# Reordering the feed-forward tail: all x groups quantised before the hidden groups, sign and magnitude split into separate ScalarE steps, finer interleaving on every engine

A Trainium2 kernel in raw Bass, reviewed for correctness before it was run.

## The reference

~~~python
import numpy as np
import jax
import jax.numpy as jnp
def _softmax(x, axis=-1):
    return jax.nn.softmax(x, axis=axis)
def _gelu(x):
    return jax.nn.gelu(x, approximate=True)
def _silu(x):
    return jax.nn.silu(x)
def _sigmoid(x):
    return jax.nn.sigmoid(x)
def _layernorm(x, axis=-1, eps=1e-05):
    m = jnp.mean(x, axis=axis, keepdims=True)
    v = jnp.var(x, axis=axis, keepdims=True)
    return (x - m) / jnp.sqrt(v + eps)
def _scatter_add(tgt, idx, src, axis=0):
    return tgt.at[idx].add(src)
def _segment_sum(src, seg, n):
    return jax.ops.segment_sum(src, seg, n)
kernel_name = 'mk_seq_preln_d1_jaxref_r8_5925ab'
def setup_inputs(seed: int=0):
    np.random.seed(seed)
    _w = jnp.asarray
    def _L0_attn_setup():
        import jax, jax.numpy as jnp
        import numpy as np
        DIM = 128
        HEADS = 16
        DIM_HEAD = 64
        INNER = HEADS * DIM_HEAD
        key = jax.random.key(seed)
        kx, kqkv, kwo, kbo = jax.random.split(key, 4)
        x = jax.random.normal(kx, (4, 256, DIM), dtype=jnp.float32)
        w_qkv = jax.random.normal(kqkv, (DIM, 3 * INNER), dtype=jnp.float32) * (1.0 / np.sqrt(DIM))
        w_out = jax.random.normal(kwo, (INNER, DIM), dtype=jnp.float32) * (1.0 / np.sqrt(INNER))
        b_out = jax.random.normal(kbo, (DIM,), dtype=jnp.float32) * 0.01
        return {'x': x, 'w_qkv': w_qkv, 'w_out': w_out, 'b_out': b_out}
    _L0_attn_in = _L0_attn_setup()
    def _L0_ffn_setup():
        import jax, jax.numpy as jnp
        import numpy as np
        BLOCK = 16
        _GRID = jnp.array([0.0, 0.5, 1.0, 1.5, 2.0, 3.0, 4.0, 6.0], dtype=jnp.float32)
        _MID = jnp.array([0.25, 0.75, 1.25, 1.75, 2.5, 3.5, 5.0], dtype=jnp.float32)
        def fp4_quant_dequant(x):
            shape = x.shape
            xb = x.reshape(shape[:-1] + (shape[-1] // BLOCK, BLOCK))
            scale = jnp.max(jnp.abs(xb), axis=-1, keepdims=True) / 6.0
            scale = jnp.maximum(scale, jnp.float32(1e-12))
            xn = xb / scale
            idx = jnp.searchsorted(_MID, jnp.abs(xn))
            q = _GRID[idx] * jnp.sign(xn) * scale
            return q.reshape(shape)
        def fp4_linear(x, w):
            xq = fp4_quant_dequant(x)
            wq = fp4_quant_dequant(w)
            return jnp.einsum('bsk,nk->bsn', xq, wq)
        key = jax.random.key(seed)
        k1, k2, k3, k4 = jax.random.split(key, 4)
        H, I = (128, 352)
        x = jax.random.normal(k1, (4, 512, H), dtype=jnp.float32)
        w_gate = jax.random.normal(k2, (I, H), dtype=jnp.float32) * 0.02
        w_up = jax.random.normal(k3, (I, H), dtype=jnp.float32) * 0.02
        w_down = jax.random.normal(k4, (H, I), dtype=jnp.float32) * 0.02
        return {'x': x, 'w_gate': w_gate, 'w_up': w_up, 'w_down': w_down}
    _L0_ffn_in = _L0_ffn_setup()
    _d = {'L0_attn_x': _L0_attn_in['x'], 'L0_attn_w_qkv': _L0_attn_in['w_qkv'], 'L0_attn_w_out': _L0_attn_in['w_out'], 'L0_attn_b_out': _L0_attn_in['b_out'], 'L0_ffn_w_gate': _L0_ffn_in['w_gate'], 'L0_ffn_w_up': _L0_ffn_in['w_up'], 'L0_ffn_w_down': _L0_ffn_in['w_down']}
    _x0 = _d['L0_attn_x']
    _d['L0_attn_x'] = jax.random.normal(jax.random.fold_in(jax.random.key(seed), 1), (1, 2048, 128), dtype=_x0.dtype)
    del _x0
    return _d
def reference(L0_attn_x, L0_attn_w_qkv, L0_attn_w_out, L0_attn_b_out, L0_ffn_w_gate, L0_ffn_w_up, L0_ffn_w_down):
    def _L0_attn_ref(x, w_qkv, w_out, b_out):
        import jax, jax.numpy as jnp
        import numpy as np
        DIM = 128
        HEADS = 16
        DIM_HEAD = 64
        INNER = HEADS * DIM_HEAD
        b, n, _ = x.shape
        scale = 1.0 / np.sqrt(DIM_HEAD)
        qkv = x @ w_qkv
        q, k, v = jnp.split(qkv, 3, axis=-1)
        reshape = lambda z: z.reshape(b, n, HEADS, DIM_HEAD).transpose(0, 2, 1, 3)
        q, k, v = (reshape(q), reshape(k), reshape(v))
        sim = jnp.einsum('bhid,bhjd->bhij', q, k) * scale
        attn = jax.nn.softmax(sim, axis=-1)
        out = jnp.einsum('bhij,bhjd->bhid', attn, v)
        out = out.transpose(0, 2, 1, 3).reshape(b, n, INNER)
        return out @ w_out + b_out
    def _L0_ffn_ref(x, w_gate, w_up, w_down):
        import jax, jax.numpy as jnp
        import numpy as np
        BLOCK = 16
        _GRID = jnp.array([0.0, 0.5, 1.0, 1.5, 2.0, 3.0, 4.0, 6.0], dtype=jnp.float32)
        _MID = jnp.array([0.25, 0.75, 1.25, 1.75, 2.5, 3.5, 5.0], dtype=jnp.float32)
        def fp4_quant_dequant(x):
            shape = x.shape
            xb = x.reshape(shape[:-1] + (shape[-1] // BLOCK, BLOCK))
            scale = jnp.max(jnp.abs(xb), axis=-1, keepdims=True) / 6.0
            scale = jnp.maximum(scale, jnp.float32(1e-12))
            xn = xb / scale
            idx = jnp.searchsorted(_MID, jnp.abs(xn))
            q = _GRID[idx] * jnp.sign(xn) * scale
            return q.reshape(shape)
        def fp4_linear(x, w):
            xq = fp4_quant_dequant(x)
            wq = fp4_quant_dequant(w)
            return jnp.einsum('bsk,nk->bsn', xq, wq)
        gate = fp4_linear(x, w_gate)
        y = fp4_linear(x, w_up)
        h = jax.nn.silu(gate) * y
        return fp4_linear(h, w_down)
    x = L0_attn_x
    x = x + _L0_attn_ref(_layernorm(x, axis=-1), L0_attn_w_qkv, L0_attn_w_out, L0_attn_b_out)
    x = x + _L0_ffn_ref(_layernorm(x, axis=-1), L0_ffn_w_gate, L0_ffn_w_up, L0_ffn_w_down)
    return x
_drawn_inputs = setup_inputs
def setup_inputs(seed=0):
    import zlib
    import numpy as np
    out = dict(_drawn_inputs(seed))
    spreads = {}
    factors = {'L0_attn_b_out': 5.528,
     'L0_ffn_w_gate': 5.535,
     'L0_ffn_w_up': 5.282,
     'L0_ffn_w_down': 5.296}
    for name, (base, spread) in spreads.items():
        noise = np.random.default_rng([zlib.crc32(name.encode()), seed]).standard_normal(out[name].shape)
        drawn = base * np.exp(spread * noise) if base else spread * noise
        out[name] = jnp.asarray(drawn.astype(out[name].dtype))
    for name, factor in factors.items():
        out[name] = (out[name] * factor).astype(out[name].dtype)
    return out
~~~

## The kernel before

This version passed the check below.

Parts that the change does not touch are left out, as marked.

~~~python
from contextlib import ExitStack
import numpy as np
import concourse.bass as bass
from concourse import mybir
F32 = mybir.dt.float32
F32R = mybir.dt.float32r
BF16 = mybir.dt.bfloat16
I32 = mybir.dt.int32
ACT = mybir.ActivationFunctionType
ALU = mybir.AluOpType
AX = mybir.AxisListType
P = 128
N = 2048
DIM = 128
HEADS = 16
DH = 64
FF = 352
BLOCK = 16
EPS = 1e-5
SCALE = DH ** -0.5
PAIRS = HEADS // 2
QC = 512
CHUNKS = N // QC
TQ = QC // P
STEPS = N // P
BODY = 2 * CHUNKS
UNITS = PAIRS * CHUNKS
ITERS = UNITS // BODY
SLOTS = CHUNKS * 2 * TQ
SLOTS_AT = [2, 3, 2, 2, 2, 2, 2, 3, 2, 3, 2, 2, 2, 3, 0, 0]
P_BUFS = 4
Q_BUFS = 4
POOL_TILES = 13
POOL_ADDS = POOL_TILES - 1
DVE_ADDS = STEPS - POOL_TILES - 1
DEN_AT, K_AT, PROJ_AT, V_AT, Q_AT = 1, 5, 9, 8, 10
MISC_AT = {DEN_AT: "den", K_AT: "K", PROJ_AT: "proj", V_AT: "V", Q_AT: "Q"}
START = 1
WEIGHTS_AT = {6: {K_AT: "gate", V_AT: "up"}, 7: {K_AT: "down"}}
PRO_KQ = CHUNKS + 2
FF_TILES = [(0, 128), (128, 128), (256, 96)]
GROUPS = N // (TQ * P)
PRO_MM = [("Q", 0), ("K", 0), ("K", 1), ("max", 0), ("K", 2), ("max", 1), ("K", 3), ("Q", 1), ("V", 0),
          ("max", 2), ("V", 1), ("V", 2), ("max", 3), ("V", 3)]
PRO_BANK = {("Q", 0): 7, ("Q", 1): 6} | {(name, c): c for name in "KV" for c in range(CHUNKS)}
PRO_MADE = [step for step in PRO_MM if step[0] != "max"]
PRO_HI = [("Q", 0), ("K", 0), ("K", 1), ("K", 2), ("K", 3), ("Q", 1)]
PRO_LO = [("K", 0), ("K", 1), ("K", 2), ("K", 3), ("Q", 0), ("Q", 1)]
WX = 6 * DIM + FF
QUANTS = [("w", 0), ("x", 0), ("x", 1), ("x", 2), ("h", 0), ("x", 3), ("h", 1), ("h", 2), ("h", 3)]
EARLY = 4
PE_ORDER = ([("T", 0), ("gu", 0), ("gu", 1), ("proj", 0), ("gu", 2), ("gu", 3), ("T", 1), ("T", 2)]
            + [("gu", k) for k in range(4, 8)] + [("down", 0)] + [("gu", k) for k in range(8, 12)]
            + [("T", 3)] + [("gu", k) for k in range(12, 16)] + [("down", 1), ("down", 2), ("down", 3)])
ACT_ORDER = ([("T", 0)] + [("silu", k) for k in range(4)] + [("T", 1), ("T", 2), ("abs", 4), ("silu", 4),
             ("silu", 5), ("abs", 5), ("silu", 6), ("silu", 7), ("abs", 6), ("ht", 0)]
             + [("silu", k) for k in range(8, 12)] + [("T", 3), ("abs", 7)]
             + [("silu", k) for k in range(12, 16)] + [("abs", 8), ("ht", 1), ("ht", 2), ("ht", 3)])
FINISH_AFTER = {6: 0, 7: 1, 8: 2}
SPLIT = 2.0 ** 22 + 1
BELOW = 1 - 2.0 ** -24
def skipped(name, w, last):
    return last and ((name in ("K", "V") and w >= CHUNKS) or (name == "Q" and w >= BODY - 2))
def misc_at(w, last):
    uses = {j: name for j, name in MISC_AT.items() if not skipped(name, w, last)}
    if last:
        uses |= WEIGHTS_AT.get(w, {})
    return dict(sorted(uses.items()))
def misc_no(it, w, name, last):
    order = [(v, n) for v in range(BODY) for n in misc_at(v, last).values()]
    if last:
        order += [(BODY, "den"), (BODY, "proj")]
    return it * (BODY * len(MISC_AT)) + order.index((w, name))
def misc_before(it, w, last):
    return it * (BODY * len(MISC_AT)) + sum(len(misc_at(v, last)) for v in range(w))
def kq_no(it, w, name, last):
    order = [(v, n) for v in range(BODY) for n in ("K", "Q") if not skipped(n, v, last)]
    return it * (BODY * 2) + PRO_KQ + order.index((w, name)) + 1
def block_kernel(nc, x_in, w_qkv, w_out, b_out, w_gate, w_up, w_down, out):
    ctx = ExitStack()
    with ctx:
        def sb(name, shape, dt=F32, stack=ctx):
            return stack.enter_context(nc.sbuf_tensor(name, shape, dt))
        def sem(name):
            return ctx.enter_context(nc.semaphore(name))
# ... lines 86 to 90 left out
        wx = sb("wx", [P, WX])
        wgu_t = sb("wgu_t", [P, 2 * FF])
        wd_t = sb("wd_t", [P, 3, DIM])
        stats = sb("stats", [P, N // P, 6])
        mv = sb("mv", [P, N // P, 2])
        root = sb("root", [P, 3, N // P])
        amax = sb("amax", [P, TQ * FF // BLOCK])
        bscale = sb("bscale", [P, 3, TQ * FF // BLOCK])
        binv = sb("binv", [P, 3, TQ * FF // BLOCK])
        attn = ExitStack()
        kk, vv = [], []
# ... lines 102 to 122 left out
        NX, NH = TQ * DIM, TQ * FF
# ... lines 124 to 136 left out
        s_ps = ctx.enter_context(nc.psum_tensor("s_ps", [P, 2, 2, QC], F32))
        mx_ps = ctx.enter_context(nc.psum_tensor("mx_ps", [P, 2, QC], F32))
        o_ps = ctx.enter_context(nc.psum_tensor("o_ps", [P, QC], F32))
        misc_ps = ctx.enter_context(nc.psum_tensor("misc_ps", [P, QC], F32))
        banks = [s_ps[:, 0, 0, :], s_ps[:, 0, 1, :], s_ps[:, 1, 0, :], s_ps[:, 1, 1, :],
                 mx_ps[:, 0, :], mx_ps[:, 1, :], o_ps[:, :], misc_ps[:, :]]
        x_loaded = [sem(f"x_loaded{i}") for i in range(GROUPS)]
        ffw_loaded = sem("ffw_loaded")
        bias_loaded = sem("bias_loaded")
# ... lines 146 to 169 left out
        o_copied = sem("o_copied")
        o_normed = sem("o_normed")
        misc_ready = sem("misc_ready")
        misc_free = sem("misc_free")
        hi_done = sem("hi_done")
        mx_ready = sem("mx_ready")
        mx_free = sem("mx_free")
        negmax_ready = sem("negmax_ready")
        maxrow_mm = sem("maxrow_mm")
        maxrow_ready = sem("maxrow_ready")
        f_scale = sem("f_scale")
        f_div = sem("f_div")
        f_abs = sem("f_abs")
        f_grid = sem("f_grid")
        f_quant = sem("f_quant")
        f_xt = sem("f_xt")
        f_xt_copied = sem("f_xt_copied")
        f_gu = sem("f_gu")
        f_silu = sem("f_silu")
        f_h = sem("f_h")
        f_ht = sem("f_ht")
        f_ht_copied = sem("f_ht_copied")
        f_down = sem("f_down")
        f_out = sem("f_out")
        stored = sem("stored")
        x_rows = x_in[0].rearrange("(t p) d -> p t d", p=P)
# ... lines 196 to 215 left out
        def each_block(a, n):
            return a.unsqueeze(2).to_broadcast([P, n, BLOCK])
        def quantised(n):
            kind, g = QUANTS[n]
            if kind == "w":
                return wx[:, :], wx[:, :], WX
            if kind == "x":
                return fx[:, :], xq[:, g * NX:(g + 1) * NX], NX
            return hh[:, g % 2, :], hq[:, g % 2, :], NH
        def buf(n):
            return n % 2 if n >= EARLY else 0
        def before(n):
            return max((m for m in range(n) if buf(m) == buf(n)), default=None)
        def v_quarter(v, c):
# ... lines 230 to 232 left out
        def _(sp):
# ... lines 234 to 241 left out
            def body(it, last):
                for w in range(BODY):
                    pair = it * 2 + w // CHUNKS
                    if w % CHUNKS == 0 and not (last and w >= CHUNKS):
                        sp.wait_ge(misc_ready, misc_no(it, w, "proj", last) + 1)
                        sp.dma_start(wo[1 - par(w)][:, :], w_out[bass.ds((pair + 1) * P, P), :]) \
                            .then_inc(wo_loaded[1 - par(w)], 16)
# ... lines 249 to 256 left out
            for g in range(GROUPS):
                sp.wait_ge(f_out, g + 1)
                sp.dma_start(out_rows[:, g * TQ:(g + 1) * TQ, :], y[:, g * TQ:(g + 1) * TQ, :]) \
                    .then_inc(stored, 16)
            sp.wait_ge(stored, 16 * GROUPS)
        @block.gpsimd
        def _(pool):
# ... lines 264 to 291 left out
            pool.sem_inc(pool_adds, START)
            def over_scale(n):
                src, _dst, width = quantised(n)
                nb = width // BLOCK
                pool.wait_ge(f_scale, n + 1)
                if before(n) is not None:
                    pool.wait_ge(f_grid, before(n) + 1)
                pool.tensor_tensor(by_block(scaled[buf(n)][:, 0:width]), by_block(src),
                                   each_block(binv[:, n % 3, 0:nb], nb), ALU.mult).then_inc(f_div, 1)
            def times_scale(n):
                kind, g = QUANTS[n]
                _src, dst, width = quantised(n)
                nb = width // BLOCK
                pool.wait_ge(f_grid, n + 1)
                if kind == "h" and g >= 2:
                    pool.wait_ge(f_ht, TQ * (g - 1))
                pool.tensor_tensor(by_block(dst), by_block(grid[buf(n)][:, 0:width]),
                                   each_block(bscale[:, n % 3, 0:nb], nb), ALU.mult).then_inc(f_quant, 1)
            def body(it, last):
                for w in range(BODY):
                    acc = acc_pool[:, w % 2, :, :]
                    for j in range(1, POOL_TILES):
                        if j == 1:
                            pool.wait_ge(den_acc, after(it, 1, w))
                        else:
                            pool.wait_ge(pool_adds, after(it, POOL_ADDS, w, j - 1))
                        pool.wait_ge(p_ready, after(it, STEPS, w, j + 1))
                        first = probs[:, 0, :, :] if j == 1 else acc
                        pool.tensor_tensor(acc, first, probs[:, j % P_BUFS, :, :], ALU.add) \
                            .then_inc(pool_adds, 1)
                        if last and w > CHUNKS and j == 9:
                            times_scale(w - CHUNKS - 1)
                    if last and w >= CHUNKS:
                        over_scale(w - CHUNKS)
            with pool.Fori(0, ITERS - 1) as it:
                body(it, False)
            body(ITERS - 1, True)
            for n in range(EARLY, len(QUANTS)):
                over_scale(n)
                times_scale(n - 1)
            times_scale(len(QUANTS) - 1)
        @block.scalar
        def _(act):
            def k_high(k, c, ps, h):
                return act.activation(k[0:DH, h, :, c * QC:(c + 1) * QC],
                                      ps[DH * h:DH * (h + 1), :].unsqueeze(1).to_broadcast([DH, 2, QC]), ACT.Copy)
            def q_high(q, ps, h, half):
                return act.activation(q[DH * half:DH * (half + 1), h, :], ps[DH * h:DH * (h + 1), :], ACT.Copy)
            def max_row(buf, count):
                act.wait_ge(maxrow_mm, count)
                act.activation(q2[buf][DH:DH + 1, :, :], mx_ps[DH:DH + 1, :, :], ACT.Copy).then_inc(maxrow_ready, 1)
            def split_weights(i, loaded):
                act.wait_ge(wqkv_loaded, loaded)
                act.activation(wqkv_hi[i][:, :, :], wqkv[:, :, :], ACT.Copy).then_inc(wqkv_high, 1)
            act.wait_ge(const_ready, 2)
            act.activation(ident_r[:, :], ident[:, :], ACT.Copy).then_inc(ident_r_ready, 1)
            split_weights(0, 16)
            for g in range(CHUNKS):
                act.wait_ge(xt_ready, g + 1)
                act.activation(xhat_hi[:, g * QC:(g + 1) * QC], banks[g], ACT.Copy).then_inc(xt_high, 1)
            for name, c in PRO_MADE:
                act.wait_ge(pro_mm, PRO_MADE.index((name, c)) + 1)
                ps = banks[PRO_BANK[name, c]]
                if name == "K":
                    k_high(kk[0], c, ps, 0)
                    k_high(kk[0], c, ps, 1).then_inc(hi_done, 1)
                elif name == "Q":
                    for h in range(2):
                        for half in range(2):
                            ins = q_high(q1[c], ps, h, half)
                    ins.then_inc(hi_done, 1)
                else:
                    act.activation(v_quarter(vv[0], c), ps, ACT.Copy).then_inc(pro_v, 1)
                if (name, c) == ("K", 3):
                    split_weights(1, 32)
            act.wait_ge(zeros_ready, 4 + Q_BUFS)
            act.sem_inc(p_ready, START)
            act.sem_inc(o_copied, START)
            max_row(0, 1)
            def size_and_sign(n):
                width = quantised(n)[2]
                act.wait_ge(f_div, n + 1)
                act.activation(sign[buf(n)][:, 0:width], scaled[buf(n)][:, 0:width], ACT.Sign)
                act.activation(scaled[buf(n)][:, 0:width], scaled[buf(n)][:, 0:width], ACT.Abs, scale=BELOW) \
                    .then_inc(f_abs, 1)
            def weights_t(name):
                if name == "down":
                    for i, (_, rows) in enumerate(FF_TILES):
                        ins = act.activation(wd_t[0:rows, i, :], misc_ps[0:rows, i * DIM:(i + 1) * DIM], ACT.Copy)
                else:
                    at0 = 0 if name == "gate" else FF
                    ins = act.activation(wgu_t[:, at0:at0 + FF], misc_ps[:, 0:FF], ACT.Copy)
                ins.then_inc(misc_free, 1)
            def body(it, last):
                for w in range(BODY):
                    for j in range(STEPS):
                        act.wait_ge(s_ready, at(it, STEPS, w, j + 1))
                        act.wait_ge(pv_done, at(it, STEPS, w, j + 1))
                        act.wait_ge(*pool_free(it, w, j))
                        act.activation(probs[:, j % P_BUFS, :, :], s_ps[:, j % 2, :, :], ACT.Exp, scale=SCALE) \
                            .then_inc(p_ready, 1)
                        if last and j - 1 in WEIGHTS_AT.get(w, {}):
                            name = WEIGHTS_AT[w][j - 1]
                            act.wait_ge(misc_ready, misc_no(it, w, name, last) + 1)
                            weights_t(name)
                        if last and w > CHUNKS and j == 2:
                            size_and_sign(w - CHUNKS - 1)
                        if w % CHUNKS == 2 and j == 2 and not last:
                            act.wait_ge(misc_ready, misc_no(it, w - 1, "Q", last) + 1)
                            split_weights(par(w), it * 32 + (w // CHUNKS + 3) * 16)
                        if j in (K_AT + 1, K_AT + 2) and not skipped("K", w, last):
                            act.wait_ge(misc_ready, misc_no(it, w, "K", last) + 1)
                            ins = k_high(kk[1 - par(w)], w % CHUNKS, misc_ps[:, :], j - K_AT - 1)
                            if j == K_AT + 2:
                                ins.then_inc(hi_done, 1)
                        if j == V_AT + 1 and not skipped("V", w, last):
                            act.wait_ge(misc_ready, misc_no(it, w, "V", last) + 1)
                            act.activation(v_quarter(vv[1 - par(w)], w % CHUNKS), misc_ps[:, :], ACT.Copy) \
                                .then_inc(misc_free, 1)
                        if Q_AT < j <= Q_AT + 4 and not skipped("Q", w, last):
                            act.wait_ge(misc_ready, misc_no(it, w, "Q", last) + 1)
                            ins = q_high(q1[(w + 2) % Q_BUFS], misc_ps[:, :], (j - Q_AT - 1) // 2, (j - Q_AT - 1) % 2)
                            if j == Q_AT + 4:
                                ins.then_inc(hi_done, 1)
                    if not (last and w == BODY - 1):
                        max_row((w + 1) % Q_BUFS, at(it, 1, w, 2))
                    act.wait_ge(pv_done, at(it, STEPS, w, STEPS + P_BUFS))
                    act.wait_ge(o_normed, after(it, 1, w))
                    act.activation(o_raw[:, w % 2, :], o_ps[:, :], ACT.Copy).then_inc(o_copied, 1)
            with act.Fori(0, ITERS - 1) as it:
                body(it, False)
            body(ITERS - 1, True)
            size_and_sign(EARLY - 1)
            for what, n in ACT_ORDER:
                if what == "abs":
                    size_and_sign(n)
                elif what == "T":
                    act.wait_ge(f_xt, n + 1)
                    act.activation(xq_t[:, n * NX:(n + 1) * NX], banks[4], ACT.Copy).then_inc(f_xt_copied, 1)
                elif what == "silu":
                    act.wait_ge(f_gu, n + 1)
                    if n >= 2:
                        act.wait_ge(f_h, n - 1)
                    act.activation(silu[:, n % 2, :], banks[2 * (n % 2)][:, 0:FF], ACT.Silu).then_inc(f_silu, 1)
                else:
                    for k in range(TQ * n, TQ * (n + 1)):
                        act.wait_ge(f_ht, k + 1)
                        if k >= 2:
                            act.wait_ge(f_down, k - 1)
                        for i, (_, rows) in enumerate(FF_TILES):
                            ins = act.activation(hq_t[0:rows, k % 2, i, :],
                                                 banks[5 + k % 2][0:rows, i * P:(i + 1) * P], ACT.Copy)
                        ins.then_inc(f_ht_copied, 1)
        @block.vector
        def _(dve):
            step = [0]
            def inc(ins):
                step[0] += 1
                ins.then_inc(dve_step, 1)
            def settle():
                dve.wait_ge(dve_step, step[0])
            def moments(tiles):
                for t in tiles:
                    inc(dve.bn_stats(stats[:, t, :], y[:, t, :]))
                settle()
# ... lines 457 to 459 left out
                inc(dve.tensor_scalar(root[:, 0, tiles[0]:tiles[-1] + 1], mv[:, tiles[0]:tiles[-1] + 1, 1],
                                      EPS, None, ALU.add))
            def inverse_root(tiles):
                v, r, a = (root[:, i, tiles[0]:tiles[-1] + 1] for i in range(3))
                settle()
                inc(dve.tensor_scalar(a.bitcast(I32), v.bitcast(I32), 1, None, ALU.logical_shift_right))
                settle()
                inc(dve.tensor_scalar(r.bitcast(I32), a.bitcast(I32), -1.0, float(0x5F3759DF), ALU.mult, ALU.add))
                for _ in range(3):
                    settle()
                    inc(dve.scalar_tensor_tensor(a, v, -0.5, r, ALU.mult, ALU.mult))
                    settle()
                    inc(dve.tensor_tensor(a, a, r, ALU.mult))
                    settle()
                    inc(dve.scalar_tensor_tensor(r, a, 1.5, r, ALU.add, ALU.mult))
            def normalised(tiles, dst, ready=None):
                settle()
                for i, t in enumerate(tiles):
                    ins = dve.tensor_scalar(dst[:, i * DIM:(i + 1) * DIM], y[:, t, :], mv[:, t, 0:1],
                                            root[:, 1, t:t + 1], ALU.subtract, ALU.mult)
                    if ready is None:
                        inc(ins)
                    else:
                        ins.then_inc(ready, 1)
            def grid_step(n, k):
                width = quantised(n)[2]
                a, c, g = scaled[buf(n)][:, 0:width], split[buf(n)][:, 0:width], grid[buf(n)][:, 0:width]
                if k == 0:
                    dve.wait_ge(f_abs, n + 1)
                    inc(dve.tensor_scalar(c, a, SPLIT, SPLIT, ALU.mult, ALU.max))
                elif k == 1:
                    settle()
                    inc(dve.tensor_tensor(a, c, a, ALU.subtract))
                elif k == 2:
                    settle()
                    if before(n) is not None:
                        dve.wait_ge(f_quant, before(n) + 1)
                    inc(dve.tensor_tensor(g, c, a, ALU.subtract))
                else:
                    settle()
                    dve.tensor_tensor(g, g, sign[buf(n)][:, 0:width], ALU.mult).then_inc(f_grid, 1)
            def grid_value(n):
                for k in range(4):
                    grid_step(n, k)
            def block_scales(n):
                src, _dst, width = quantised(n)
                nb, b = width // BLOCK, n % 3
                if n >= 3:
                    dve.wait_ge(f_quant, n - 2)
                settle()
                inc(dve.tensor_reduce(amax[:, 0:nb], by_block(src), AX.X, ALU.max, apply_absolute_value=True))
                settle()
                inc(dve.tensor_scalar(bscale[:, b, 0:nb], amax[:, 0:nb], 1.0 / 6.0, 1e-12, ALU.mult, ALU.max))
                settle()
                dve.reciprocal(binv[:, b, 0:nb], bscale[:, b, 0:nb]).then_inc(f_scale, 1)
            def quant_x(g):
                tiles = range(g * TQ, (g + 1) * TQ)
                moments(tiles)
                inverse_root(tiles)
                normalised(tiles, fx)
                block_scales(QUANTS.index(("x", g)))
            def k_low(k, c, ps, h):
                cols = slice(c * QC, (c + 1) * QC)
                return dve.tensor_tensor(k[DH:P, h, 0, cols], ps[DH * h:DH * (h + 1), :],
                                         k[0:DH, h, 0, cols].bitcast(F32), ALU.subtract)
            def q_low(buf, ps, h):
                return dve.tensor_tensor(q2[buf][0:DH, h, :], ps[DH * h:DH * (h + 1), :],
                                         q1[buf][0:DH, h, :].bitcast(F32), ALU.subtract)
            def max_slot(n, count):
                dve.wait_ge(mx_ready, count)
# ... lines 530 to 540 left out
            def normalise(it, w, last):
                dve.wait_ge(misc_free, misc_no(it, w, "den", last) + START + 1)
                dve.wait_ge(o_copied, after(it, 1, w))
                dve.tensor_tensor(o_norm[:, :], o_raw[:, (w - 1) % 2, :], rden[:, :], ALU.mult).then_inc(o_normed, 1)
            def add_projection(it, w, last):
                c = (w - 1) % CHUNKS
                yc = y[:, c * TQ:(c + 1) * TQ, :]
                dve.wait_ge(misc_ready, misc_no(it, w, "proj", last) + 1)
                dve.tensor_tensor(yc, yc, misc_ps[:, :].rearrange("p (t d) -> p t d", t=TQ), ALU.add) \
                    .then_inc(misc_free, 1)
# ... lines 551 to 568 left out
            for name, c in PRO_LO:
                dve.wait_ge(hi_done, PRO_HI.index((name, c)) + 1)
                for h in range(2):
                    if name == "K":
# ... lines 573 to 585 left out
            def body(it, last):
                for w in range(BODY):
                    ahead = not (last and w == BODY - 1)
                    sums = acc_dve[:, w % 2, :, :]
                    for j in range(STEPS):
# ... lines 591 to 609 left out
                        for n in slots[2:]:
                            max_slot(n, at(it, SLOTS, w + 1, n + 1))
                        if w % CHUNKS == 2 and j == 3 and not last:
                            split_weights(par(w), it * 2 + w // CHUNKS + 3)
                        if last and w == CHUNKS and j == PROJ_AT + 3:
                            dve.wait_ge(ffw_loaded, 80)
                            block_scales(0)
                        if last and w > CHUNKS:
                            tiles = range((w - CHUNKS - 1) * TQ, (w - CHUNKS) * TQ)
                            if 3 <= j <= 6:
                                grid_step(w - CHUNKS - 1, j - 3)
                            if j == PROJ_AT + 1:
                                dve.wait_ge(misc_free, misc_no(it, w, "proj", last) + START + 1)
                                moments(tiles)
                            if j == PROJ_AT + 2:
# ... lines 625 to 627 left out
                            if j == PROJ_AT + 4:
                                block_scales(w - CHUNKS)
                        if j == POOL_TILES + 1:
                            dve.wait_ge(p_ready, after(it, STEPS, w, j + 1))
# ... lines 632 to 634 left out
                            dve.wait_ge(p_ready, after(it, STEPS, w, j + 1))
                            dve.wait_ge(dve_adds, at(it, DVE_ADDS, w, j - POOL_TILES - 1 + DVE_ADDS))
                            dve.tensor_tensor(sums, sums, probs[:, j % P_BUFS, :, :], ALU.add).then_inc(dve_adds, 1)
                    dve.wait_ge(pool_adds, after(it, POOL_ADDS, w, POOL_ADDS))
                    dve.wait_ge(dve_adds, at(it, DVE_ADDS, w, 2 * DVE_ADDS))
                    dve.tensor_tensor(sums, sums, acc_pool[:, w % 2, :, :], ALU.add).then_inc(den_acc, 1)
            with dve.Fori(0, ITERS - 1) as it:
                body(it, False)
            body(ITERS - 1, True)
            for t in range(TQ):
                invert(ITERS - 1, BODY, True, t)
            normalise(ITERS - 1, BODY, True)
            def hidden(g):
                for k in range(TQ * g, TQ * (g + 1)):
                    dve.wait_ge(f_silu, k + 1)
                    dve.tensor_tensor(hh[:, g % 2, (k % TQ) * FF:(k % TQ + 1) * FF], silu[:, k % 2, :],
                                      banks[2 * (k % 2) + 1][:, 0:FF], ALU.mult).then_inc(f_h, 1)
                dve.wait_ge(f_h, TQ * (g + 1))
                block_scales(QUANTS.index(("h", g)))
            def finish(g):
                yg = y[:, g * TQ:(g + 1) * TQ, :]
                dve.wait_ge(f_down, TQ * (g + 1))
                dve.tensor_tensor(yg, yg, banks[7].rearrange("p (t d) -> p t d", t=TQ), ALU.add).then_inc(f_out, 1)
            grid_value(EARLY - 1)
            hidden(0)
            add_projection(ITERS - 1, BODY, True)
            dve.wait_ge(misc_free, misc_no(ITERS - 1, BODY, "proj", True) + START + 1)
            for n in range(EARLY + 1, len(QUANTS) + 1):
                if n < len(QUANTS):
                    kind, g = QUANTS[n]
                    quant_x(g) if kind == "x" else hidden(g)
                grid_value(n - 1)
                if n - 1 in FINISH_AFTER:
                    finish(FINISH_AFTER[n - 1])
            finish(GROUPS - 1)
        @block.tensor
        def _(pe):
            def project(ps, i, part, c):
                cols = slice(c * QC, (c + 1) * QC)
                pe.matmul(ps, wqkv_hi[i][:, part, :], xhat_hi[:, cols], start=True, stop=False)
                pe.matmul(ps, wqkv_lo[i][:, part, :], xhat_hi[:, cols], start=False, stop=False)
                return pe.matmul(ps, wqkv_hi[i][:, part, :], xhat_lo[:, cols], start=False, stop=True)
            def project_v(ps, i, c):
                for t in range(TQ):
                    rows = slice((c * TQ + t) * P, (c * TQ + t + 1) * P)
                    dst = ps[:, t * P:(t + 1) * P]
                    pe.matmul(dst, xhat_hi[:, rows], wqkv_hi[i][:, 2, :], start=True, stop=False)
                    pe.matmul(dst, xhat_hi[:, rows], wqkv_lo[i][:, 2, :], start=False, stop=False)
                    ins = pe.matmul(dst, xhat_lo[:, rows], wqkv_hi[i][:, 2, :], start=False, stop=True)
                return ins
            def scores(buf, k, q, j, maximum=None, between=lambda: None):
                keys = slice(j * P, (j + 1) * P)
                for h in range(2):
                    pe.matmul(s_ps[:, buf, h, :], k[:, h, 0, keys], q1[q][:, h, :], start=True, stop=False)
                if maximum is not None:
                    pe.wait_ge(maxrow_ready, maximum)
                between()
                for h in range(2):
                    ins = pe.matmul(s_ps[:, buf, h, :], k[:, h, 1, keys], q2[q][:, h, :], start=False, stop=True)
                return ins
            def max_scores(n, k, q):
# ... lines 696 to 704 left out
            for g in range(CHUNKS):
                pe.wait_ge(xhat_ready, TQ * (g + 1))
                for t in range(TQ):
                    row = (g * TQ + t) * DIM
                    ins = pe.transpose(banks[g][:, t * P:(t + 1) * P], xhat[:, row:row + DIM], ident[:, :])
                ins.then_inc(xt_ready, 1)
            pe.wait_ge(wqkv_split, 1)
            for name, c in PRO_MM:
# ... lines 713 to 724 left out
                else:
                    project(ps, 0, 0 if name == "Q" else 1, c).then_inc(pro_mm, 1)
            pe.wait_ge(ident_r_ready, 1)
            pe.wait_ge(negmax_ready, 1)
# ... lines 729 to 731 left out
            scores(0, kk[0], 0, 0, 1).then_inc(s_ready, 1)
            pe.wait_ge(pro_lo, len(PRO_LO))
            pe.sem_inc(pv_done, P_BUFS)
            def misc(name, it, w, last):
# ... lines 736 to 750 left out
                elif name in ("gate", "up"):
                    pe.wait_ge(f_quant, 1)
                    for i, (row, rows) in enumerate(FF_TILES):
                        col = (i if name == "gate" else 3 + i) * DIM
# ... lines 755 to 776 left out
            def body(it, last):
                for w in range(BODY):
                    ahead = not (last and w == BODY - 1)
                    pe.wait_ge(misc_free, misc_before(it, w, last) + START)
                    for j in range(STEPS):
# ... lines 782 to 800 left out
                        if j == STEPS - 2 and ahead:
                            pe.wait_ge(negmax_ready, at(it, 1, w, 2))
                            max_rows().then_inc(maxrow_mm, 1)
                        if j == STEPS - 1 and ahead:
                            pe.wait_ge(p_ready, after(it, STEPS, w, j))
                            scores(0, kk[par(w + 1)], (w + 1) % Q_BUFS, 0, at(it, 1, w, 2)).then_inc(s_ready, 1)
# ... lines 807 to 810 left out
            def transpose_h(k, g):
                if k >= 2:
                    pe.wait_ge(f_ht_copied, k - 1)
                for i, (col, rows) in enumerate(FF_TILES):
                    start = (k % TQ) * FF + col
                    ins = pe.transpose(banks[5 + k % 2][0:rows, i * P:(i + 1) * P], hq[:, g % 2, start:start + rows],
                                       ident[:, :])
                ins.then_inc(f_ht, 1)
            def down(k):
                pe.wait_ge(f_ht_copied, k + 1)
                for i, (_, rows) in enumerate(FF_TILES):
                    ins = pe.matmul(banks[7][:, (k % TQ) * DIM:(k % TQ + 1) * DIM], hq_t[0:rows, k % 2, i, :],
                                    wd_t[0:rows, i, :], start=(i == 0), stop=(i == len(FF_TILES) - 1))
                ins.then_inc(f_down, 1)
            for what, n in PE_ORDER:
                if what == "T":
                    pe.wait_ge(f_quant, QUANTS.index(("x", n)) + 1)
                    if n:
                        pe.wait_ge(f_xt_copied, n)
                    for t in range(TQ):
                        row = (n * TQ + t) * DIM
                        ins = pe.transpose(banks[4][:, t * P:(t + 1) * P], xq[:, row:row + DIM], ident[:, :])
                    ins.then_inc(f_xt, 1)
                elif what == "gu":
                    pe.wait_ge(f_xt_copied, n // TQ + 1)
                    if n >= 2:
                        pe.wait_ge(f_h, n - 1)
                    for i in range(2):
                        ins = pe.matmul(banks[2 * (n % 2) + i][:, 0:FF], xq_t[:, n * P:(n + 1) * P],
                                        wgu_t[:, i * FF:(i + 1) * FF], start=True, stop=True)
                    ins.then_inc(f_gu, 1)
                elif what == "proj":
                    misc("proj", ITERS - 1, BODY, True)
                else:
                    pe.wait_ge(f_quant, QUANTS.index(("h", n)) + 1)
                    if n == 0:
                        pe.wait_ge(misc_free, misc_no(ITERS - 1, BODY, "proj", True) + START + 1)
                    else:
                        pe.wait_ge(f_out, n)
                    transpose_h(TQ * n, n)
                    for k in range(TQ * n, TQ * (n + 1)):
                        if k + 1 < TQ * (n + 1):
                            transpose_h(k + 1, n)
                        down(k)
_INS = ["L0_attn_x", "L0_attn_w_qkv", "L0_attn_w_out", "L0_attn_b_out", "L0_ffn_w_gate", "L0_ffn_w_up",
        "L0_ffn_w_down"]
def kernel(**inputs):
    import concourse.bacc as bacc
    from concourse.bass_utils import run_bass_kernel_spmd
    nc = bacc.Bacc("TRN2", target_bir_lowering=False, num_devices=1)
    arrays, args = {}, []
    for name in _INS:
        a = np.ascontiguousarray(inputs[name])
        arrays[f"in_{name}"] = a
        args.append(nc.dram_tensor(f"in_{name}", a.shape, mybir.dt.from_np(a.dtype), kind="ExternalInput").ap())
    out = nc.dram_tensor("out", (1, N, DIM), F32, kind="ExternalOutput").ap()
# ... lines 867 to 869 left out
~~~

## The change

The feed-forward tail is rescheduled so that the last x group is quantised before any hidden group, and gate/up matmuls, SiLU, quantisation, transposes and down projections interleave per 128-row tile. The sign of a value is now taken straight from the unscaled source, so ScalarE can compute it while GpSimd is still dividing by the block scale; a new semaphore `f_sign` publishes it. VectorE spreads the four grid steps of an earlier quantisation between the hidden products, and GpSimd follows an explicit `POOL_ORDER`. The aim is to shorten the tail by keeping all four compute engines busy.

~~~diff
--- before.py
+++ after.py
@@ -46,18 +46,20 @@
 PRO_MADE = [step for step in PRO_MM if step[0] != "max"]
 PRO_HI = [("Q", 0), ("K", 0), ("K", 1), ("K", 2), ("K", 3), ("Q", 1)]
 PRO_LO = [("K", 0), ("K", 1), ("K", 2), ("K", 3), ("Q", 0), ("Q", 1)]
 WX = 6 * DIM + FF
-QUANTS = [("w", 0), ("x", 0), ("x", 1), ("x", 2), ("h", 0), ("x", 3), ("h", 1), ("h", 2), ("h", 3)]
+QUANTS = [("w", 0), ("x", 0), ("x", 1), ("x", 2), ("x", 3), ("h", 0), ("h", 1), ("h", 2), ("h", 3)]
 EARLY = 4
-PE_ORDER = ([("T", 0), ("gu", 0), ("gu", 1), ("proj", 0), ("gu", 2), ("gu", 3), ("T", 1), ("T", 2)]
-            + [("gu", k) for k in range(4, 8)] + [("down", 0)] + [("gu", k) for k in range(8, 12)]
-            + [("T", 3)] + [("gu", k) for k in range(12, 16)] + [("down", 1), ("down", 2), ("down", 3)])
-ACT_ORDER = ([("T", 0)] + [("silu", k) for k in range(4)] + [("T", 1), ("T", 2), ("abs", 4), ("silu", 4),
-             ("silu", 5), ("abs", 5), ("silu", 6), ("silu", 7), ("abs", 6), ("ht", 0)]
-             + [("silu", k) for k in range(8, 12)] + [("T", 3), ("abs", 7)]
-             + [("silu", k) for k in range(12, 16)] + [("abs", 8), ("ht", 1), ("ht", 2), ("ht", 3)])
-FINISH_AFTER = {6: 0, 7: 1, 8: 2}
+PE_ORDER = ([("T", 0), ("T", 1), ("gu", 0), ("gu", 1), ("proj", 0), ("T", 2)] + [("gu", k) for k in range(2, 12)]
+            + [("T", 3), ("gu", 12), ("gu", 13), ("ht", 0), ("gu", 14), ("ht", 1), ("down", 0), ("gu", 15)]
+            + [step for k in range(2, 16) for step in (("ht", k), ("down", k - 1))] + [("down", 15)])
+ACT_ORDER = ([("T", 0), ("T", 1), ("silu", 0), ("silu", 1), ("T", 2), ("sign", 4), ("abs", 4)]
+             + [("silu", k) for k in range(2, 6)] + [("sign", 5), ("silu", 6), ("abs", 5), ("silu", 7)]
+             + [("silu", 8), ("silu", 9), ("sign", 6), ("silu", 10), ("abs", 6), ("silu", 11)]
+             + [("T", 3), ("silu", 12), ("silu", 13), ("ht", 0), ("sign", 7), ("silu", 14), ("ht", 1), ("silu", 15)]
+             + [("abs", 7), ("ht", 2), ("sign", 8), ("ht", 3), ("abs", 8)] + [("ht", k) for k in range(4, 16)])
+POOL_ORDER = [("times", 3), ("over", 4), ("over", 5), ("times", 4), ("over", 6), ("times", 5), ("over", 7),
+              ("times", 6), ("over", 8), ("times", 7), ("times", 8)]
 SPLIT = 2.0 ** 22 + 1
 BELOW = 1 - 2.0 ** -24
 def skipped(name, w, last):
     return last and ((name in ("K", "V") and w >= CHUNKS) or (name == "Q" and w >= BODY - 2))
@@ -178,8 +180,9 @@
         maxrow_mm = sem("maxrow_mm")
         maxrow_ready = sem("maxrow_ready")
         f_scale = sem("f_scale")
         f_div = sem("f_div")
+        f_sign = sem("f_sign")
         f_abs = sem("f_abs")
         f_grid = sem("f_grid")
         f_quant = sem("f_quant")
         f_xt = sem("f_xt")
@@ -325,12 +328,10 @@
                         over_scale(w - CHUNKS)
             with pool.Fori(0, ITERS - 1) as it:
                 body(it, False)
             body(ITERS - 1, True)
-            for n in range(EARLY, len(QUANTS)):
-                over_scale(n)
-                times_scale(n - 1)
-            times_scale(len(QUANTS) - 1)
+            for what, n in POOL_ORDER:
+                over_scale(n) if what == "over" else times_scale(n)
         @block.scalar
         def _(act):
             def k_high(k, c, ps, h):
                 return act.activation(k[0:DH, h, :, c * QC:(c + 1) * QC],
@@ -367,12 +368,17 @@
             act.wait_ge(zeros_ready, 4 + Q_BUFS)
             act.sem_inc(p_ready, START)
             act.sem_inc(o_copied, START)
             max_row(0, 1)
-            def size_and_sign(n):
+            def signs(n):
+                src, _dst, width = quantised(n)
+                act.wait_ge(f_scale, n + 1)
+                if before(n) is not None:
+                    act.wait_ge(f_grid, before(n) + 1)
+                act.activation(sign[buf(n)][:, 0:width], src, ACT.Sign).then_inc(f_sign, 1)
+            def sizes(n):
                 width = quantised(n)[2]
                 act.wait_ge(f_div, n + 1)
-                act.activation(sign[buf(n)][:, 0:width], scaled[buf(n)][:, 0:width], ACT.Sign)
                 act.activation(scaled[buf(n)][:, 0:width], scaled[buf(n)][:, 0:width], ACT.Abs, scale=BELOW) \
                     .then_inc(f_abs, 1)
             def weights_t(name):
                 if name == "down":
@@ -394,9 +400,10 @@
                             name = WEIGHTS_AT[w][j - 1]
                             act.wait_ge(misc_ready, misc_no(it, w, name, last) + 1)
                             weights_t(name)
                         if last and w > CHUNKS and j == 2:
-                            size_and_sign(w - CHUNKS - 1)
+                            signs(w - CHUNKS - 1)
+                            sizes(w - CHUNKS - 1)
                         if w % CHUNKS == 2 and j == 2 and not last:
                             act.wait_ge(misc_ready, misc_no(it, w - 1, "Q", last) + 1)
                             split_weights(par(w), it * 32 + (w // CHUNKS + 3) * 16)
                         if j in (K_AT + 1, K_AT + 2) and not skipped("K", w, last):
@@ -420,12 +427,15 @@
                     act.activation(o_raw[:, w % 2, :], o_ps[:, :], ACT.Copy).then_inc(o_copied, 1)
             with act.Fori(0, ITERS - 1) as it:
                 body(it, False)
             body(ITERS - 1, True)
-            size_and_sign(EARLY - 1)
+            signs(EARLY - 1)
+            sizes(EARLY - 1)
             for what, n in ACT_ORDER:
-                if what == "abs":
-                    size_and_sign(n)
+                if what == "sign":
+                    signs(n)
+                elif what == "abs":
+                    sizes(n)
                 elif what == "T":
                     act.wait_ge(f_xt, n + 1)
                     act.activation(xq_t[:, n * NX:(n + 1) * NX], banks[4], ACT.Copy).then_inc(f_xt_copied, 1)
                 elif what == "silu":
@@ -433,16 +443,15 @@
                     if n >= 2:
                         act.wait_ge(f_h, n - 1)
                     act.activation(silu[:, n % 2, :], banks[2 * (n % 2)][:, 0:FF], ACT.Silu).then_inc(f_silu, 1)
                 else:
-                    for k in range(TQ * n, TQ * (n + 1)):
-                        act.wait_ge(f_ht, k + 1)
-                        if k >= 2:
-                            act.wait_ge(f_down, k - 1)
-                        for i, (_, rows) in enumerate(FF_TILES):
-                            ins = act.activation(hq_t[0:rows, k % 2, i, :],
-                                                 banks[5 + k % 2][0:rows, i * P:(i + 1) * P], ACT.Copy)
-                        ins.then_inc(f_ht_copied, 1)
+                    act.wait_ge(f_ht, n + 1)
+                    if n >= 2:
+                        act.wait_ge(f_down, n - 1)
+                    for i, (_, rows) in enumerate(FF_TILES):
+                        ins = act.activation(hq_t[0:rows, n % 2, i, :],
+                                             banks[5 + n % 2][0:rows, i * P:(i + 1) * P], ACT.Copy)
+                    ins.then_inc(f_ht_copied, 1)
         @block.vector
         def _(dve):
             step = [0]
             def inc(ins):
@@ -496,8 +505,9 @@
                         dve.wait_ge(f_quant, before(n) + 1)
                     inc(dve.tensor_tensor(g, c, a, ALU.subtract))
                 else:
                     settle()
+                    dve.wait_ge(f_sign, n + 1)
                     dve.tensor_tensor(g, g, sign[buf(n)][:, 0:width], ALU.mult).then_inc(f_grid, 1)
             def grid_value(n):
                 for k in range(4):
                     grid_step(n, k)
@@ -643,31 +653,38 @@
             body(ITERS - 1, True)
             for t in range(TQ):
                 invert(ITERS - 1, BODY, True, t)
             normalise(ITERS - 1, BODY, True)
-            def hidden(g):
-                for k in range(TQ * g, TQ * (g + 1)):
-                    dve.wait_ge(f_silu, k + 1)
-                    dve.tensor_tensor(hh[:, g % 2, (k % TQ) * FF:(k % TQ + 1) * FF], silu[:, k % 2, :],
-                                      banks[2 * (k % 2) + 1][:, 0:FF], ALU.mult).then_inc(f_h, 1)
-                dve.wait_ge(f_h, TQ * (g + 1))
-                block_scales(QUANTS.index(("h", g)))
+            def hidden(k):
+                g = k // TQ
+                if g >= 2 and k % TQ == 0:
+                    dve.wait_ge(f_div, QUANTS.index(("h", g - 2)) + 1)
+                    dve.wait_ge(f_sign, QUANTS.index(("h", g - 2)) + 1)
+                dve.wait_ge(f_silu, k + 1)
+                dve.tensor_tensor(hh[:, g % 2, (k % TQ) * FF:(k % TQ + 1) * FF], silu[:, k % 2, :],
+                                  banks[2 * (k % 2) + 1][:, 0:FF], ALU.mult).then_inc(f_h, 1)
             def finish(g):
                 yg = y[:, g * TQ:(g + 1) * TQ, :]
                 dve.wait_ge(f_down, TQ * (g + 1))
                 dve.tensor_tensor(yg, yg, banks[7].rearrange("p (t d) -> p t d", t=TQ), ALU.add).then_inc(f_out, 1)
             grid_value(EARLY - 1)
-            hidden(0)
             add_projection(ITERS - 1, BODY, True)
             dve.wait_ge(misc_free, misc_no(ITERS - 1, BODY, "proj", True) + START + 1)
-            for n in range(EARLY + 1, len(QUANTS) + 1):
-                if n < len(QUANTS):
-                    kind, g = QUANTS[n]
-                    quant_x(g) if kind == "x" else hidden(g)
-                grid_value(n - 1)
-                if n - 1 in FINISH_AFTER:
-                    finish(FINISH_AFTER[n - 1])
-            finish(GROUPS - 1)
+            quant_x(GROUPS - 1)
+            for g in range(GROUPS):
+                h = QUANTS.index(("h", g))
+                for k in range(TQ):
+                    hidden(TQ * g + k)
+                    if g:
+                        grid_step(h - 2, k)
+                dve.wait_ge(f_h, TQ * (g + 1))
+                block_scales(h)
+            finish(0)
+            grid_value(h - 1)
+            finish(1)
+            grid_value(h)
+            finish(2)
+            finish(3)
         @block.tensor
         def _(pe):
             def project(ps, i, part, c):
                 cols = slice(c * QC, (c + 1) * QC)
@@ -840,19 +857,17 @@
                                         wgu_t[:, i * FF:(i + 1) * FF], start=True, stop=True)
                     ins.then_inc(f_gu, 1)
                 elif what == "proj":
                     misc("proj", ITERS - 1, BODY, True)
+                elif what == "ht":
+                    pe.wait_ge(f_quant, QUANTS.index(("h", n // TQ)) + 1)
+                    transpose_h(n, n // TQ)
                 else:
-                    pe.wait_ge(f_quant, QUANTS.index(("h", n)) + 1)
                     if n == 0:
                         pe.wait_ge(misc_free, misc_no(ITERS - 1, BODY, "proj", True) + START + 1)
-                    else:
-                        pe.wait_ge(f_out, n)
-                    transpose_h(TQ * n, n)
-                    for k in range(TQ * n, TQ * (n + 1)):
-                        if k + 1 < TQ * (n + 1):
-                            transpose_h(k + 1, n)
-                        down(k)
+                    elif n % TQ == 0:
+                        pe.wait_ge(f_out, n // TQ)
+                    down(n)
 _INS = ["L0_attn_x", "L0_attn_w_qkv", "L0_attn_w_out", "L0_attn_b_out", "L0_ffn_w_gate", "L0_ffn_w_up",
         "L0_ffn_w_down"]
 def kernel(**inputs):
     import concourse.bacc as bacc
~~~

## The check

The check is the build for the chip, then a run in the instruction-level simulator with its race detector on. The run must end, and the outputs must be finite and agree with the reference within bounds. The ways it can end:

A. it passes
B. a data race: two accesses to the same memory (SBUF, PSUM or DRAM) that nothing orders, a PSUM bank conflict among them
C. a semaphore race: a wait that different increments can meet, or an increment or clear that is not ordered with a wait and can change what the wait sees
D. deadlock or hang: instructions wait on each other for ever, whether the build finds the cycle, the simulator stops, or the run times out
E. NaN or inf turns up in an output or on the way
F. wrong values: finite, but they differ from the reference by more than the check allows
G. a read of memory that was never written or still holds another tile's data, or an access out of bounds
H. the build refuses the kernel: no space, an operand or instruction that the hardware rules do not allow, or a check of the builder such as low-precision accumulation
I. the chip stops the program with an error

## The review, before the run

The numbering now is w=0, x0..x3=1..4, h0..h3=5..8. `buf` gives 0 for 0–4, 6 and 8, and 1 for 5 and 7. `before` gives 4→3, 5→None, 6→4, 7→5, 8→6. Both buffers already held 1408-wide hidden groups, so widths fit.

**Counter order.** Every counting wait assumes increments in order of n.
- `f_scale`: 0–3 in the body, then `quant_x(3)` gives 4 and `block_scales(h)` gives 5–8.
- `f_div`, `f_quant`: `POOL_ORDER` has over 4..8 and times 3..8, each ascending.
- `f_sign`, `f_abs`: ascending in `ACT_ORDER`.
- `f_grid`: 3, then `grid_step(h - 2, k)` for 4, 5, 6, then 7 and 8.
- Each of these semaphores has one incrementing engine.

**New reader of the sources.** `signs` reads `fx`, `hh` or `wx` on ScalarE.
- `fx`: every rewrite follows `grid_step(n, 3)` of the previous group on VectorE, which now has `dve.wait_ge(f_sign, n + 1)` and earlier waited `f_abs`, hence `f_div`. For x3, `grid_value(3)` precedes `quant_x(GROUPS - 1)`. Safe.
- `hh`: two slots. Groups 2 and 3 wait both `f_div` and `f_sign` of h(g-2): 6 and 7. Safe.
- `wx`: written in place by `times_scale(0)`, after `f_grid` 1, which follows `f_sign` 1. Safe.
- Reads come after the writes through `act.wait_ge(f_scale, n + 1)`, and `block_scales` settles or waits `f_h` first.

**Work buffers.** `sign` and `scaled` are rewritten only after `f_grid` of `before(n)`. `grid` is rewritten after `f_quant` of `before(n)`. The three `binv`/`bscale` slots are protected by `f_quant >= n - 2`. `hq` is protected by `f_ht` 4 and 8.

**PSUM.**
- Banks 0–3: `gu` n waits `f_h >= n - 1`.
- Bank 4: each T waits the previous copy.
- Banks 5 and 6: `transpose_h` waits `f_ht_copied >= k - 1`. `hq_t` waits `f_down >= n - 1`.
- Bank 7: down 0 waits for the projection to be consumed; down 4, 8 and 12 wait `f_out` 1, 2 and 3. The three matmuls of one accumulation stay adjacent, so interleaved transposes do not disturb the accumulation bits.

**Deadlock walk.**
- T0, T1, gu0, gu1 and proj need no hidden result, so `add_projection` and `quant_x(3)` finish and give `f_scale` 5.
- over4 lets ScalarE pass abs4 and reach silu2, 3. h0 completes and gives `f_scale` 6, so over5 runs before times4 blocks. That releases abs5, which stands before silu7.
- hidden7 and `grid_step(4, 3)` release times4. Then over6 releases abs6 before silu11, while T3 gets `f_quant` 5.
- `grid_step(5, 3)` releases times5, so ht0 can run before gu14. down0 needs the ht0 copy, which ScalarE does before silu14.
- hidden15 and `block_scales(8)` precede `finish(0)`, so sign8 does not block ht3. ht4 needs `f_quant` 7 (times6), available from `grid_step(6, 3)`. down3 then permits `finish(0)`.
- `grid_value(7)` feeds ht8 before down7, which `finish(1)` needs. `grid_value(8)` feeds ht12 before down11, which `finish(2)` needs. No cycle.

**Numerics.** The block inverse is positive, so the source has the same sign as the scaled value. If scaling underflows, the grid value is zero anyway. The `BELOW` tie handling is unchanged.

**Build.** One more semaphore and no new tensor or operand rule. `size_and_sign` and `FINISH_AFTER` have no remaining use in the code shown.

**Least trusted place.** T1 now precedes `proj`, so `xq_t[:, 512:1024]` can be written before the last projection has read `o_norm` and `wo`. If the unseen allocation overlays that range on those buffers, it races. Group 0 was already written at that point, and the large key buffers head the attention allocation, so an overlay on `o_norm` or `wo` is unlikely.

Chances: A 0.90, B 0.04, C 0.01, D 0.02, E 0.002, F 0.018, G 0.005, H 0.004, I 0.001.

Forecast: A

## The result

The version passed the check.

## Which parts matter

Each of these was run through the same check:

- the change without its part at lines 500 to 653 (from `dve.tensor_tensor(g, g, sign[buf(n)][:, 0:width], ALU.mult).then_inc(f`) of the kernel before: was refused by the build ("ValueError: ('h', 4) is not in list /   line 880, in kernel: block_kernel(nc, *args, out) /   line 454, in block_kernel: @block.vector")

## Why

The run ended with no race and with values in bounds. The lines shown account for part of that as follows.

**Pool order against ScalarE order.** This chain runs through three in-order engines.
- `POOL_ORDER` places `("over", 5)` before `("times", 4)`. `times_scale(4)` waits for `f_grid` 5, which comes from `grid_step(4, 3)`, and in the VectorE code that step follows `hidden(7)`.
- `hidden(7)` waits for `f_silu` 8. ScalarE issues `("silu", 7)` after `("abs", 5)`, which waits for `f_div` 6, the increment of `over_scale(5)`.
- With the two Pool entries swapped, `over_scale(5)` would sit behind a wait that needs it, and Pool, ScalarE and VectorE would stop (not run).

The same pattern holds one group later. `("over", 6)` precedes `("times", 5)`, and `("abs", 6)` precedes `("silu", 11)`.

**Bank 7.** Each group of four `down` steps fills the bank, and `finish` reads it.
- `down(4)`, `down(8)` and `down(12)` follow `pe.wait_ge(f_out, n // TQ)`, with values 1, 2 and 3.
- Apart from that wait, `down(4)` itself waits for the copy of transpose 4, and that can be done before `finish(0)` has read. Nothing else shown orders the two, so leaving the wait out would be a race (not run).
- The three matmuls of one `down` stay adjacent, and the transposes between `down` steps go to banks 5 and 6.

**First use of banks 5 and 6.** `("ht", 0)` and `("ht", 1)` now come ahead of the `misc_free` wait in front of `down(0)`, and `transpose_h` waits for a copy only from k = 2. One wait that orders them in the lines shown is `pe.wait_ge(f_quant, QUANTS.index(("h", n // TQ)) + 1)`, value 6; TensorE's earlier `f_xt_copied` and `f_h` waits, in `T` and `gu`, order them too.
- `f_quant` 6 follows `f_grid` 6, and VectorE issues `grid_step(5, 3)` after its last `max_slot` and after it has waited for the `misc_free` increment of `add_projection`.
- `f_grid` 6 also follows `f_abs` 6, and ScalarE issues that after its last `max_row` and its last copy of `o_ps`.

**Sources read by `signs`.**
- `f_scale` orders the read after the write, through `act.wait_ge(f_scale, n + 1)`.
- For the in-place rewrite of `wx`, `times_scale(0)` waits for `f_grid` 1, after VectorE waited for `f_sign` 1.
- For `hh`, `hidden` waits for `f_div` and `f_sign` 6 at k = 8, and 7 at k = 12.

Those direct waits are partly a second guard. ScalarE issues `sign` 5 and `abs` 5 before `silu` 7, and VectorE has waited for `silu` 7 before it reaches `hidden(8)`. The earlier kernel ordered the sign by the later `f_abs` increment alone, and it passed.

**Numbers.** The quantisation waits use positions in `QUANTS`, and each of their counters rises in that order on one engine. `bscale` is at least 1e-12, so its reciprocal is positive and the source carries the sign of the scaled value, unless the product underflows to zero, where the grid value is zero as well.

**The run with a part left out.** Without lines 500 to 653 the old `hidden(g)` met the new caller, which passes `TQ * g + k`. At g = 1, k = 0 it looked up `("h", 4)` and the build stopped. The definition and its caller must therefore change together. The run says nothing of the `f_sign` wait in that part, because nothing was simulated.

**Not settled.** No run removes a single wait or swaps an order entry. Whether `xq_t` shares bytes with attention buffers is in lines left out. The pass shows only that the earlier T1 caused no reported race.

## On a chip

The pass leaves the behaviour of the new overlap on a chip open: the Trainium skill's "VectorE: DVE Perf Modes" and "SBUF — State Buffer" pages give a known trn2 deadlock under dense semaphore increments from several engines, and say that a VectorE instruction with two SBUF inputs contends with GpSimd reads, which this tail is meant to overlap more. Whether Sign and Silu share one activation table set, and so whether the finer alternation costs table loads, rests on nothing shown.

## The review in hindsight

The forecast of A was right. The step that decided it was the deadlock walk, above all "over5 runs before times4 blocks. That releases abs5, which stands before silu7", together with the bank 7 waits on `f_out` 1, 2 and 3.

There is one real gap. "Banks 5 and 6: `transpose_h` waits `f_ht_copied >= k - 1`" covers only k of 2 and more. `("ht", 0)` and `("ht", 1)` moved ahead of the `misc_free` wait and write banks that attention used, and the review did not close their first use. TensorE's earlier `f_xt_copied` and `f_h` waits close it, and the `f_quant` 6 wait does so again.

The review rightly credited the `hh` reuse to the new `f_div` and `f_sign` waits; ScalarE's order before `silu` 7 and `silu` 11 gives the same ordering a second time. The suspicion about `xq_t` was fairly marked, since the allocation is left out.

## What to carry to other kernels

When in-order engines are given new static work lists, walk all lists together with the semaphore values: a wait placed one entry too early can block the entry that would meet it. For a PSUM bank that changes phase, check the first write as well as the steady-state reuse, since a guard that starts at k = 2 leaves two writes to be ordered by something else. When a helper changes its argument from group to tile, change every caller with it; here the build refused the mixture.
